# Retimed static schedule for a hand-synchronised Flamingo layer: new unit offsets, per-kind stack semaphores, split bias add, earlier FFN weight load

A Trainium2 kernel in raw Bass, reviewed for correctness before it was run.

## The reference

~~~python
import numpy as np
import jax
import jax.numpy as jnp
def _softmax(x, axis=-1):
    return jax.nn.softmax(x, axis=axis)
def _gelu(x):
    return jax.nn.gelu(x, approximate=True)
def _silu(x):
    return jax.nn.silu(x)
def _sigmoid(x):
    return jax.nn.sigmoid(x)
def _layernorm(x, axis=-1, eps=1e-05):
    m = jnp.mean(x, axis=axis, keepdims=True)
    v = jnp.var(x, axis=axis, keepdims=True)
    return (x - m) / jnp.sqrt(v + eps)
def _scatter_add(tgt, idx, src, axis=0):
    return tgt.at[idx].add(src)
def _segment_sum(src, seg, n):
    return jax.ops.segment_sum(src, seg, n)
kernel_name = 'mk_flamingo_gated_d1_seqx_r4_e5b247'
def setup_inputs(seed: int=0):
    np.random.seed(seed)
    _w = jnp.asarray
    def _rec_inputs():
        import jax
        import jax.numpy as jnp
        _rk = jax.random.key(seed)
        x = -0.0002928 + 1 * jax.random.normal(jax.random.fold_in(_rk, 1), (8, 512, 256), jnp.float32)
        _lenS = 512 - jax.random.randint(jax.random.fold_in(_rk, 7), (8,), 0, max(1, 512 // 4) + 1, jnp.int32)
        _lenS2 = 512 - jax.random.randint(jax.random.fold_in(_rk, 8), (8,), 0, max(1, 512 // 4) + 1, jnp.int32)
        _ctx_512P = jax.random.normal(jax.random.fold_in(_rk, 11), (8, 16, 128), jnp.float32)
        _ctx_512c = jax.random.dirichlet(jax.random.fold_in(_rk, 511), 0.3 * jnp.ones((16,), jnp.float32), (8, 512))
        _ctx_512t = jnp.einsum('bsk,bkd->bsd', _ctx_512c, _ctx_512P)
        _ctx_512t = _ctx_512t * jax.lax.rsqrt(jnp.mean(jnp.square(_ctx_512t)) + 1e-12) * 0.953939
        ctx_512 = 0.00222621 + 0.99962 * (_ctx_512t + 0.3 * jax.random.normal(jax.random.fold_in(_rk, 611), (8, 512, 128), jnp.float32))
        _g = jax.random.normal(jax.random.fold_in(_rk, 9001), (2, 1), jnp.float32)
        _g = jnp.sign(_g) * jnp.maximum(jnp.abs(_g), 1.0) + (_g == 0) * 1.0
        g_xattn = _g[0]
        g_ffn = _g[1]
        return (x, ctx_512, g_xattn, g_ffn)
    x, ctx_512, g_xattn, g_ffn = _rec_inputs()
    def _L0_xattn_setup():
        import jax, jax.numpy as jnp
        import numpy as np
        B, T, TC, C, CC, H = (2, 512, 128, 256, 128, 16)
        D = C // H
        def _heads(t):
            b, l, _ = t.shape
            return t.reshape(b, l, H, D).transpose(0, 2, 1, 3)
        key = jax.random.key(seed)
        ks = jax.random.split(key, 18)
        w = lambda k, i, o: jax.random.normal(k, (i, o), jnp.float32) / np.sqrt(i).astype(np.float32)
        return {'x': jax.random.normal(ks[0], (B, T, C), jnp.float32), 'cross_input': jax.random.normal(ks[1], (B, TC, CC), jnp.float32), 'Wk': w(ks[2], C, C), 'bk': jnp.zeros((C,), jnp.float32), 'Wq': w(ks[3], C, C), 'bq': jnp.zeros((C,), jnp.float32), 'Wv': w(ks[4], C, C), 'bv': jnp.zeros((C,), jnp.float32), 'Wck': w(ks[5], CC, C), 'bck': jnp.zeros((C,), jnp.float32), 'Wcq': w(ks[6], C, C), 'bcq': jnp.zeros((C,), jnp.float32), 'Wcv': w(ks[7], CC, C), 'bcv': jnp.zeros((C,), jnp.float32), 'Wp': w(ks[8], C, C), 'bp': jnp.zeros((C,), jnp.float32)}
    _L0_xattn_all = _L0_xattn_setup()
    _L0_xattn_in = {k: v for k, v in _L0_xattn_all.items() if k in ('Wk', 'bk', 'Wq', 'bq', 'Wv', 'bv', 'Wck', 'bck', 'Wcq', 'bcq', 'Wcv', 'bcv', 'Wp', 'bp')}
    del _L0_xattn_all
    def _L0_ffn_setup():
        import jax, jax.numpy as jnp
        import numpy as np
        B, S, D_MODEL, D_HIDDEN = (4, 512, 256, 1024)
        def act_quant(x):
            scale = 127.0 / jnp.clip(jnp.max(jnp.abs(x), axis=-1, keepdims=True), 1e-05)
            return jnp.clip(jnp.round(x * scale), -128, 127) / scale
        def weight_quant(w):
            scale = 1.0 / jnp.clip(jnp.mean(jnp.abs(w)), 1e-05)
            return jnp.clip(jnp.round(w * scale), -1, 1) / scale
        def bit_linear(x, w):
            xq = x + jax.lax.stop_gradient(act_quant(x) - x)
            wq = w + jax.lax.stop_gradient(weight_quant(w) - w)
            return jnp.einsum('bsd,hd->bsh', xq, wq)
        def depthwise_conv1d(x_bcl, w, b):
            y = jax.lax.conv_general_dilated(x_bcl, w, window_strides=(1,), padding=[(1, 1)], dimension_numbers=('NCH', 'OIH', 'NCH'), feature_group_count=x_bcl.shape[1])
            return y + b[None, :, None]
        key = jax.random.key(seed)
        ks = jax.random.split(key, 5)
        lim1 = 1.0 / np.sqrt(D_MODEL)
        lim2 = 1.0 / np.sqrt(D_HIDDEN)
        limc = 1.0 / np.sqrt(3.0)
        return {'x': jax.random.normal(ks[0], (B, S, D_MODEL), dtype=jnp.float32), 'w1': jax.random.uniform(ks[1], (D_HIDDEN, D_MODEL), jnp.float32, -lim1, lim1), 'conv_w': jax.random.uniform(ks[2], (D_HIDDEN, 1, 3), jnp.float32, -limc, limc), 'conv_b': jax.random.uniform(ks[3], (D_HIDDEN,), jnp.float32, -limc, limc), 'w2': jax.random.uniform(ks[4], (D_MODEL, D_HIDDEN), jnp.float32, -lim2, lim2)}
    _L0_ffn_all = _L0_ffn_setup()
    _L0_ffn_in = {k: v for k, v in _L0_ffn_all.items() if k in ('w1', 'conv_w', 'conv_b', 'w2')}
    del _L0_ffn_all
    return {'x': x, 'ctx_512': ctx_512, 'g_xattn': g_xattn, 'g_ffn': g_ffn, 'L0_xattn_Wk': _L0_xattn_in['Wk'], 'L0_xattn_bk': _L0_xattn_in['bk'], 'L0_xattn_Wq': _L0_xattn_in['Wq'], 'L0_xattn_bq': _L0_xattn_in['bq'], 'L0_xattn_Wv': _L0_xattn_in['Wv'], 'L0_xattn_bv': _L0_xattn_in['bv'], 'L0_xattn_Wck': _L0_xattn_in['Wck'], 'L0_xattn_bck': _L0_xattn_in['bck'], 'L0_xattn_Wcq': _L0_xattn_in['Wcq'], 'L0_xattn_bcq': _L0_xattn_in['bcq'], 'L0_xattn_Wcv': _L0_xattn_in['Wcv'], 'L0_xattn_bcv': _L0_xattn_in['bcv'], 'L0_xattn_Wp': _L0_xattn_in['Wp'], 'L0_xattn_bp': _L0_xattn_in['bp'], 'L0_ffn_w1': _L0_ffn_in['w1'], 'L0_ffn_conv_w': _L0_ffn_in['conv_w'], 'L0_ffn_conv_b': _L0_ffn_in['conv_b'], 'L0_ffn_w2': _L0_ffn_in['w2']}
def reference(x, ctx_512, g_xattn, g_ffn, L0_xattn_Wk, L0_xattn_bk, L0_xattn_Wq, L0_xattn_bq, L0_xattn_Wv, L0_xattn_bv, L0_xattn_Wck, L0_xattn_bck, L0_xattn_Wcq, L0_xattn_bcq, L0_xattn_Wcv, L0_xattn_bcv, L0_xattn_Wp, L0_xattn_bp, L0_ffn_w1, L0_ffn_conv_w, L0_ffn_conv_b, L0_ffn_w2):
    import jax
    import jax.numpy as jnp
    def _L0_xattn_ref(x, cross_input, Wk, bk, Wq, bq, Wv, bv, Wck, bck, Wcq, bcq, Wcv, bcv, Wp, bp):
        import jax, jax.numpy as jnp
        import numpy as np
        B, T, TC, C, CC, H = (2, 512, 128, 256, 128, 16)
        D = C // H
        def _heads(t):
            b, l, _ = t.shape
            return t.reshape(b, l, H, D).transpose(0, 2, 1, 3)
        scale = np.float32(1.0 / np.sqrt(D))
        q = _heads(x @ Wq + bq)
        k = _heads(x @ Wk + bk)
        v = _heads(x @ Wv + bv)
        att = jnp.einsum('bhqd,bhkd->bhqk', q, k) * scale
        causal = jnp.tril(jnp.ones((T, T), bool))
        att = jnp.where(causal[None, None], att, -jnp.inf)
        y = jnp.einsum('bhqk,bhkd->bhqd', jax.nn.softmax(att, axis=-1), v)
        qc = _heads(x @ Wcq + bcq)
        kc = _heads(cross_input @ Wck + bck)
        vc = _heads(cross_input @ Wcv + bcv)
        attc = jnp.einsum('bhqd,bhkd->bhqk', qc, kc) * scale
        y = y + jnp.einsum('bhqk,bhkd->bhqd', jax.nn.softmax(attc, axis=-1), vc)
        y = y.transpose(0, 2, 1, 3).reshape(x.shape[0], T, C)
        return y @ Wp + bp
    def _L0_ffn_ref(x, w1, conv_w, conv_b, w2):
        import jax, jax.numpy as jnp
        import numpy as np
        B, S, D_MODEL, D_HIDDEN = (4, 512, 256, 1024)
        def act_quant(x):
            scale = 127.0 / jnp.clip(jnp.max(jnp.abs(x), axis=-1, keepdims=True), 1e-05)
            return jnp.clip(jnp.round(x * scale), -128, 127) / scale
        def weight_quant(w):
            scale = 1.0 / jnp.clip(jnp.mean(jnp.abs(w)), 1e-05)
            return jnp.clip(jnp.round(w * scale), -1, 1) / scale
        def bit_linear(x, w):
            xq = x + jax.lax.stop_gradient(act_quant(x) - x)
            wq = w + jax.lax.stop_gradient(weight_quant(w) - w)
            return jnp.einsum('bsd,hd->bsh', xq, wq)
        def depthwise_conv1d(x_bcl, w, b):
            y = jax.lax.conv_general_dilated(x_bcl, w, window_strides=(1,), padding=[(1, 1)], dimension_numbers=('NCH', 'OIH', 'NCH'), feature_group_count=x_bcl.shape[1])
            return y + b[None, :, None]
        h = bit_linear(x, w1)
        h = depthwise_conv1d(h.transpose(0, 2, 1), conv_w, conv_b)
        h = h.transpose(0, 2, 1)
        h = jax.nn.silu(h)
        return bit_linear(h, w2)
    x = x + jnp.tanh(g_xattn[0]) * _L0_xattn_ref(_layernorm(x, axis=-1), ctx_512, L0_xattn_Wk, L0_xattn_bk, L0_xattn_Wq, L0_xattn_bq, L0_xattn_Wv, L0_xattn_bv, L0_xattn_Wck, L0_xattn_bck, L0_xattn_Wcq, L0_xattn_bcq, L0_xattn_Wcv, L0_xattn_bcv, L0_xattn_Wp, L0_xattn_bp)
    x = x + jnp.tanh(g_ffn[0]) * _L0_ffn_ref(_layernorm(x, axis=-1), L0_ffn_w1, L0_ffn_conv_w, L0_ffn_conv_b, L0_ffn_w2)
    return x
_drawn_inputs = setup_inputs
def setup_inputs(seed=0):
    import zlib
    import numpy as np
    out = dict(_drawn_inputs(seed))
    spreads = {'L0_xattn_bk': (0.0, 0.8),
     'L0_xattn_bq': (0.0, 0.766),
     'L0_xattn_bv': (0.0, 0.1),
     'L0_xattn_bck': (0.0, 0.8),
     'L0_xattn_bcq': (0.0, 0.503),
     'L0_xattn_bcv': (0.0, 0.1),
     'L0_xattn_bp': (0.0, 0.1)}
    factors = {}
    for name, (base, spread) in spreads.items():
        noise = np.random.default_rng([zlib.crc32(name.encode()), seed]).standard_normal(out[name].shape)
        drawn = base * np.exp(spread * noise) if base else spread * noise
        out[name] = jnp.asarray(drawn.astype(out[name].dtype))
    for name, factor in factors.items():
        out[name] = (out[name] * factor).astype(out[name].dtype)
    return out
~~~

## The kernel before

This version passed the check below.

Parts that the change does not touch are left out, as marked.

~~~python
from contextlib import ExitStack
import concourse.bass as bass
from concourse import mybir
P = 128
B, T, C = 8, 512, 256
CC = 128
H, D = 16, 16
F = 1024
NT = T // P
CH = C // P
HH = H // CH
G, GH = 4, 4
NF = F // P
PARTS = 6
KR = PARTS * D
KS_ROWS = KR + 2
MASKED = -1.0e37
MAGIC = 12582912.0
QMAX = 127.0
EPS = 1e-5
SCALE = 1.0 / D ** 0.5
NEWTON = 4
ALU = mybir.AluOpType
ACT = mybir.ActivationFunctionType
# ... lines 25 to 27 left out
AX = mybir.AxisListType
KINDS = ("q", "k", "qc", "kc")
QUERY = {"q": True, "k": False, "qc": True, "kc": False}
FIRST_BLOCKS = {True: (0, 1, 2), False: (2, 1, 0)}
REPEATS = {True: ((0, 48, 32), (0, 80, 16)), False: ((16, 48, 32), (32, 80, 16))}
MAX_BANKS = []
for _typ in range(2):
    for _t in range(NT):
        _n = {0: 4, 1: 2}.get(_t, 1) if _typ == 0 else 1
        MAX_BANKS += [(_typ, _t, _h, _n) for _h in range(0, GH, _n)]
NMAX = len(MAX_BANKS)
NST = 8
MAXES, ST_BANKS, STEPS = G * NMAX, G * NST * GH, G * NST
NORM_PIECES = 9 + 3 * NEWTON
SLOTS = 3
MAX_SLOTS = 2
MISC = 3
def width(step):
    return T if step >= NT else T - P * step
UNITS = NST * GH
ALL = G * UNITS
AT = dict(w0=22, w1=54, w2=86, w3=117, weigh=1, projection_gap=3, high_lag=2, full_lag=1, values_lag=3, projection_1=121, projection_0=57, load=15, copy_self=19, copy_context=4,
          turn_lag=3, divide_lag=1, y_turn=12, y_copy_lag=1, combine=17, add_lag=2, ffn_norm=22, quantise=33, z_turn=37,
          hidden=41, hidden_gap=5, unscale_lag=1, mid_lag=3, left_lag=6, tanh_lag=8, act_max=85, peak_lag=1, respread_lag=2,
          round_gap=2, round_lag=1, ffn_out=119, norm=35, norm_turn=47, norm_copy_lag=2, shift_lag=1, shift_high_lag=1,
          smooth=25, wpe=12, wdve=29)
AT.update({"projection_1":123})
WINDOWS = (AT["w0"], AT["w1"], AT["w2"], AT["w3"])
WEIGH = AT["weigh"]
MAX_WINDOWS = ((1, 0, WINDOWS[3] - ALL, WINDOWS[0]), (2, 0, WINDOWS[0], WINDOWS[1]), (3, 0, WINDOWS[1], WINDOWS[2]),
               (0, 1, WINDOWS[2], WINDOWS[3]), (1, 1, WINDOWS[3], WINDOWS[0] + ALL))
FILLS = ("norm_turn", "project", "shift", "turn", "y_turn", "combine", "z_turn", "spread", "hidden", "peak", "respread", "ffn_out",
         "abs_total", "weights_turn")
FREES = ("norm_copy", "free_projection", "shift_high", "divide", "y_copy", "add_residual", "z_copy", "spread_copy", "unscale", "peak_take",
         "respread_copy", "result", "abs_mean", "weights_copy")
SMOOTH = ((-1, AT["smooth"]/100), (0, 1-AT["smooth"]/50), (1, AT["smooth"]/100))
def plan(first=False):
    more = [[] for _ in range(ALL)]
    def put(unit, name, ahead, *args):
        if unit >= ALL:
            unit, ahead = unit - ALL, ahead - 1
        more[unit].append((name, ahead, args))
    def projection(unit, ahead, half):
        for n in range(len(KINDS) + 2):
            at = unit + AT["projection_gap"] * n
# ... lines 73 to 88 left out
            put(at + AT["turn_lag"], "turn", 0, g, typ)
            put(at + AT["turn_lag"] + AT["divide_lag"], "divide", 0, g, typ)
    for n in range(2):
        put(AT["y_turn"] + 2 * n, "y_turn", -1, n)
        put(AT["y_turn"] + AT["y_copy_lag"] + 2 * n, "y_copy", -1, n)
        put(AT["combine"] + 2 * n, "combine", -1, n)
        put(AT["combine"] + 1 + 2 * n, "combine_end", -1, n)
        put(AT["combine"] + AT["add_lag"] + 2 * n, "add_residual", -1, n)
    put(25, "residual", 0)
    put(60, "add_bias", 0)
    for n in range(NORM_PIECES):
        put(AT["ffn_norm"] + n // 2, "ffn_norm", -1, n)
    for n in range(7):
        put(AT["quantise"] + n // 2, "quantise", -1, n)
    put(AT["quantise"] + 3, "diagonal", -1)
    put(AT["z_turn"], "z_turn", -1)
    put(AT["z_turn"] + 1, "z_copy", -1)
    put(AT["z_turn"] + 2, "spread", -1)
    put(AT["z_turn"] + 3, "spread_copy", -1)
# ... lines 108 to 152 left out
            put(40 + 3 * n, "weights_copy", 0, n)
    steps = []
    for unit in range(ALL):
        g, s, hh = unit // UNITS, unit % UNITS // GH, unit % GH
        steps += sorted(more[unit], key=lambda step: step[0] in FILLS) + [("attend", 0, (g, s, hh))] + behind[unit]
    return steps
WORK = {"project": (4, 0), "project_end": (4, 0), "combine": (4, 0), "combine_end": (4, 0), "turn": (2, 2), "shift": (2, 0),
        "y_turn": (2, 0), "norm_turn": (2, 0), "z_turn": (2, 0), "spread": (4, 0), "hidden": (2, 0), "peak": (2, 0),
        "respread": (4, 0), "ffn_out": (4, 0), "ffn_out_end": (4, 0), "free_projection": (0, 0), "divide": (0, 2),
        "add_residual": (0, 3), "ffn_norm": (0, 1), "norm": (0, 1), "quantise": (0, 3), "unscale": (0, 3), "silu": (0, 3), "left_tap": (0, 3),
        "act_max": (0, 3), "peak_take": (0, 4), "round": (0, 1.5), "result": (0, 4), "attend": (1, 0), "weigh": (4, 0), "maxima": (AT["wpe"]/10, AT["wdve"]/10)}
def spread_maxima(more):
    load = []
    for unit in range(ALL):
        g, s, hh = unit // UNITS, unit % UNITS // GH, unit % GH
        share = width(s) / T
        both = [share, 0]
        if hh == WEIGH:
            both[0] += 4 * (width(s - 1) / T if s else 1)
        for name, _, args in more[unit]:
# ... lines 173 to 203 left out
NUMBERS = number_uses()
USES = NUMBERS[4, "z_turn", ()] - NUMBERS[3, "z_turn", ()]
def use_of(b, name, *args):
# ... lines 207 to 210 left out
    return n % MISC, b * (USES // MISC) + n // MISC
def run(eng, todo):
    def take(steps, b):
        for name, ahead, args in steps:
# ... lines 215 to 222 left out
    take(iteration(B), B)
def wait(eng, sem, count):
    if not (isinstance(count, int) and count <= 0):
        eng.wait_ge(sem, count)
class Chain:
    def __init__(self, eng, sem, per_batch):
        self.eng, self.sem, self.per = eng, sem, per_batch
    def begin(self, b):
        self.base, self.n = b * self.per, 0
    def add(self, ins):
        ins.then_inc(self.sem, 1)
        self.n += 1
    def settle(self):
# ... lines 236 to 241 left out
def flamingo_layer(nc, x, ctx_in, g_xattn, g_ffn, Wk, bk, Wq, bq, Wv, bv, Wck, bck, Wcq, bcq, Wcv, bcv,
                   Wp, bp, w1, conv_w, conv_b, w2, out):
    with ExitStack() as stack:
        def sb(name, shape, dt=F32):
            return stack.enter_context(nc.sbuf_tensor(name, shape, dt))
        def ps(name, shape, dt=F32):
            return stack.enter_context(nc.psum_tensor(name, shape, dt))
        def sem(name):
            return stack.enter_context(nc.semaphore(name))
        split_dram = nc.dram_tensor("split_parts", (len(KINDS), 3, C, T), BF16).ap()
# ... lines 252 to 257 left out
        W = {k: sb("w_" + k, [P, 1 if k in ("kc", "vc") else CH, C]) for k in ("q", "k", "qc", "kc", "v", "vc", "p")}
# ... lines 259 to 310 left out
        misc = ps("misc", [P, MISC, T])
        weights_in, rows_in, w_raw_in = sem("weights_in"), sem("rows_in"), sem("w_raw_in")
        zeroed, const_ready, ones_rows = sem("zeroed"), sem("const_ready"), sem("ones_rows")
        tanh_done, setup_mm, setup_chain = sem("tanh_done"), sem("setup_mm"), sem("setup_chain")
        w_chain = sem("w_chain")
        x_loaded, c_loaded, norm_chain = sem("x_loaded"), sem("c_loaded"), sem("norm_chain")
        filled, freed = [sem(f"filled{n}") for n in range(MISC)], [sem(f"freed{n}") for n in range(MISC)]
        high_ready, rest_ready, mid_ready, low_ready = sem("high_ready"), sem("rest_ready"), sem("mid_ready"), sem("low_ready")
        parts_out, blocks_in = [sem(f"parts_out{n}") for n in range(2)], [sem(f"blocks_in{n}") for n in range(2)]
        stacks_in = [sem(f"stacks_in{h}") for h in range(CH)]
        max_full, max_done = sem("max_full"), sem("max_done")
        shift_high, shift_ready = sem("shift_high"), sem("shift_ready")
        shifts_in = [sem(f"shifts_in{g}") for g in range(G)]
        st_full, probs_ready, pv_done = sem("st_full"), sem("probs_ready"), sem("pv_done")
        y_copied, rec_ready, y_ready = sem("y_copied"), sem("rec_ready"), sem("y_ready")
        res_loaded, res_ready = sem("res_loaded"), sem("res_ready")
        ffn_chain, zq_ready, diag_ready = sem("ffn_chain"), sem("zq_ready"), sem("diag_ready")
        mid_tap, right_tap, two_taps, all_taps = sem("mid_tap"), sem("right_tap"), sem("two_taps"), sem("all_taps")
        tanh_ready, act2_ready, act_max_ready = sem("tanh_ready"), sem("act2_ready"), sem("act_max_ready")
        max_chain, rediag_ready = sem("max_chain"), sem("rediag_ready")
        scaled_ready, hq_ready, out_done = sem("scaled_ready"), sem("hq_ready"), sem("out_done")
        ROOT_STEPS = NT + 10 + 3 * NEWTON
        NORM_CHAIN = ROOT_STEPS + NT
        FFN_CHAIN = ROOT_STEPS + NT + 5 + NT
        MAX_CHAIN = 4
        SETUP_CHAIN = 5
        W_CHAIN = 10
        DMAS_OF_SETUP = 13
# ... lines 339 to 349 left out
        def wait_bank(pe, b, step, after=()):
            bank, before = use_of(b, *step)
            wait_all_freed(pe, b, [other for other in after if use_of(b, *other)[0] != bank])
            wait(pe, freed[bank], before)
        def fill(ins, b, *step):
            ins.then_inc(filled[use_of(b, *step)[0]], 1)
# ... lines 356 to 359 left out
        def _(sp):
            for n, v in enumerate((bv, bcv, bp)):
                sp.dma_start(rows[:, n * C:(n + 1) * C], v.rearrange("(a n) -> a n", a=1)).then_inc(rows_in, 16)
            for n, v in enumerate((g_xattn, g_ffn)):
                sp.dma_start(rows[:, 3 * C + n:3 * C + n + 1], v.rearrange("(a n) -> a n", a=1)).then_inc(rows_in, 16)
            for k, w in (("q", Wq), ("k", Wk), ("qc", Wcq), ("kc", Wck), ("v", Wv), ("vc", Wcv), ("p", Wp)):
                sp.dma_start(W[k][:, :, :], w.rearrange("(a p) n -> p a n", p=P)).then_inc(weights_in, 16)
            for k, v in (("q", bq), ("k", bk), ("qc", bcq), ("kc", bck)):
                sp.dma_start(bias[k][:, :], v.rearrange("(a p) -> p a", p=P), allow_slow_non_contiguous=True).then_inc(weights_in, 16)
            sp.dma_start(conv_taps[:, :, :], conv_w.rearrange("(i p) o c -> p i (o c)", p=P)).then_inc(weights_in, 16)
            sp.dma_start(conv_bias[:, :], conv_b.rearrange("(i p) -> p i", p=P), allow_slow_non_contiguous=True).then_inc(weights_in, 16)
            def weights(b, n):
                if n == 0:
                    sp.dma_start(w_raw[0].rearrange("p (i n) -> p i n", n=C), w1.rearrange("(i p) n -> p i n", p=P)).then_inc(w_raw_in, 16)
                    sp.dma_start(w_raw[1].rearrange("p (i n) -> p i n", n=F), w2.rearrange("(i p) n -> p i n", p=P)).then_inc(w_raw_in, 16)
            def load(b):
                if not isinstance(b, int) or b > 0:
                    wait_filled(sp, b - 1, "norm_turn", CH)
                sp.dma_start(x_in[:, :, :], x[b].rearrange("(t p) c -> p t c", p=P)).then_inc(x_loaded, 16)
                sp.dma_start(c_in[:, :, :], ctx_in[b].rearrange("(t p) c -> p t c", p=P)).then_inc(c_loaded, 16)
            def halves(b, half, n):
                return b * len(KINDS) + (half * len(KINDS) + n) // 2
            def parts_to_dram(b, half, n):
                sp.wait_ge(low_ready, b * 2 * len(KINDS) + half * len(KINDS) + n + 1)
                sp.dma_start(split_dram[n, :, half * P:(half + 1) * P, :].rearrange("a p t -> p a t"),
                             parts[:, n % 2, :, :]).then_inc(parts_out[n % 2], 16)
            def blocks(b, half, n):
                kind = KINDS[n]
                sp.wait_ge(parts_out[n % 2], (halves(b, half, n) + 1) * 16)
                if n == 0 and (not isinstance(b, int) or b > 0):
                    sp.wait_ge(st_full, ((b - 1) * STEPS + 2 * (half + 1) * NST) * GH)
                by_depth = split_dram[n, :, half * P:(half + 1) * P, :].rearrange("a (h d) t -> a d h t", d=D)
                for place, part in enumerate(FIRST_BLOCKS[QUERY[kind]]):
                    sp.dma_start(stacks[kind][place * D:(place + 1) * D, half * HH:(half + 1) * HH, :],
                                 by_depth[part]).then_inc(blocks_in[n % 2], 16)
            def repeats(b, half, n):
                kind, heads = KINDS[n], slice(half * HH, (half + 1) * HH)
                sp.wait_ge(blocks_in[n % 2], (halves(b, half, n) + 1) * 48)
                for fr, to, cnt in REPEATS[QUERY[kind]]:
                    sp.dma_start(stacks[kind][to:to + cnt, heads, :],
                                 stacks[kind][fr:fr + cnt, heads, :]).then_inc(stacks_in[half], 16)
            def shift_low(b, g):
                sp.wait_ge(shift_ready, b * G + g + 1)
                for n, kind in enumerate(("q", "qc")):
                    for part in range(2):
                        sp.dma_start(stacks[kind][KR + part:KR + part + 1, g * GH:(g + 1) * GH, :],
                                     shifts[n * GH:(n + 1) * GH, part, :]).then_inc(shifts_in[g], 16)
            def residual(b):
                if not isinstance(b, int) or b > 0:
                    wait_freed(sp, b - 1, "combine", 1)
                sp.dma_start(x_res[:, :, :], x[b].rearrange("(t p) c -> p t c", p=P)).then_inc(res_loaded, 16)
            def store(b, n):
                wait_freed(sp, b, "ffn_out", n)
                sp.dma_start(out[b].rearrange("(t p) c -> p t c", p=P)[:, 2 * n:2 * n + 2, :],
                             x_mid[:, 2 * n:2 * n + 2, :]).then_inc(out_done, 16)
            run(sp, dict(weights=weights, load=load, parts_out=parts_to_dram, blocks=blocks, repeats=repeats, shift_low=shift_low,
                         residual=residual, store=store))
            sp.wait_ge(out_done, B * 32)
        @block.gpsimd
        def _(pool):
            for m in (ident, ident_bf, mask_q, mask_k):
                pool.memset(m[:, :], 0.0).then_inc(zeroed, 1)
            pool.memset(zero[:, :], 0.0).then_inc(zeroed, 1)
            pool.memset(ones[:, :], 1.0).then_inc(const_ready, 1)
            pool.memset(val[:, :, :, :, D:D + 1], 1.0).then_inc(const_ready, 1)
# ... lines 425 to 435 left out
            for kind in ("k", "kc"):
                pool.memset(stacks[kind][KR:KS_ROWS, :, :], 1.0).then_inc(ones_rows, 1)
            def rest_of(b, half, n):
                if n >= len(KINDS):
                    return
                nth = b * 2 * len(KINDS) + half * len(KINDS) + n
                slot = rest[:, n % 2, :]
                pool.wait_ge(high_ready, nth + 1)
                wait_freed(pool, b, "project", half, n)
                pool.tensor_tensor(slot, slot, parts[:, n % 2, 0, :], ALU.subtract).then_inc(rest_ready, 1)
                pool.wait_ge(rest_ready, nth + 1)
                pool.tensor_tensor(parts[:, n % 2, 1, :], slot, zero[:, :].to_broadcast([P, T]), ALU.add).then_inc(mid_ready, 1)
                pool.wait_ge(mid_ready, nth + 1)
                pool.tensor_tensor(parts[:, n % 2, 2, :], slot, parts[:, n % 2, 1, :], ALU.subtract).then_inc(low_ready, 1)
            def shift_low(b, g):
                pool.wait_ge(shift_high, b * G + g + 1)
                wait_freed(pool, b, "shift", g)
                pool.tensor_tensor(shifts[:, 1, :], shifts_full[:, :], shifts[:, 0, :], ALU.subtract).then_inc(shift_ready, 1)
            def add_bias(b):
                pool.wait_ge(res_loaded, (b + 1) * 16)
                for t in range(NT):
                    pool.tensor_tensor(x_res[:, t, :], x_res[:, t, :], bp_all[:, :], ALU.add).then_inc(res_ready, 1)
            def add_right(b, i):
                tap = taps[:, i % SLOTS, :]
                pool.wait_ge(right_tap, b * NF + i + 1)
                pool.tensor_tensor(tap, tap, right[:, i % 2, :], ALU.add).then_inc(two_taps, 1)
            def diagonals(factors):
                return pool.tensor_tensor(diag[:, :, :], ident[:, :].unsqueeze(1).to_broadcast([P, NT, P]),
                                          factors.unsqueeze(2).to_broadcast([P, NT, P]), ALU.mult)
            def diagonal(b):
                pool.wait_ge(ffn_chain, (b + 1) * FFN_CHAIN)
# ... lines 467 to 470 left out
            def divide(b, g, typ):
                if typ == 1:
                    wait_all_freed(pool, b, [("turn", g, 0), ("turn", g, 1)])
                    both = y_self[:, :, g * GH:(g + 1) * GH, :]
                    pool.tensor_tensor(both, both, y_ctx[:, :, :, :], ALU.add).then_inc(y_ready, 1)
            def scale(b, i):
                if i == 0:
                    wait_freed(pool, b, "respread")
                wait(pool, hq_ready, b * NF + max(0, i - 1))
                pool.tensor_tensor(scaled[:, i % 2, :], act2[:, i, :], rescale[:, :], ALU.mult).then_inc(scaled_ready, 1)
            run(pool, dict(add_bias=add_bias, add_right=add_right, diagonal=diagonal, rediagonal=rediagonal,
                           rest=rest_of, shift_low=shift_low, divide=divide, scale=scale))
        @block.scalar
        def _(act):
# ... lines 485 to 487 left out
            def norm_copy(b, a):
                wait_filled(act, b, "norm_turn", a)
                free(act.activation(xT[:, a, :], bank_of(b, "norm_turn", a), ACT.Copy), b, "norm_turn", a)
            def high(b, half, n):
                if n < len(KINDS):
                    wait_filled(act, b, "project", half, n)
                    wait(act, parts_out[n % 2], (b * len(KINDS) + (half * len(KINDS) + n) // 2) * 16)
                    bank, biases = bank_of(b, "project", half, n), bias[KINDS[n]][:, half:half + 1]
                    act.activation(parts[:, n % 2, 0, :], bank, ACT.Identity, bias=biases).then_inc(high_ready, 1)
# ... lines 497 to 500 left out
            def shift_high_of(b, g):
                wait_filled(act, b, "shift", g)
                wait(act, shifts_in[(g - 1) % G], 64 * (b + (1 if g else 0)))
                bank = bank_of(b, "shift", g)[0:2 * GH, :]
                act.activation(shifts[:, 0, :], bank, ACT.Copy).then_inc(shift_high, 1)
                free(act.activation(shifts_full[:, :], bank, ACT.Copy), b, "shift", g)
            def copy_y(b, g, typ):
                act.wait_ge(pv_done, b * STEPS + g * NST + (typ + 1) * NT)
                if g:
                    wait_filled(act, b, "turn", g - 1, typ)
                elif not isinstance(b, int) or b > 0:
                    wait_filled(act, b - 1, "turn", G - 1, typ)
                act.activation(y_raw[:, typ, :], ps_y[:, :], ACT.Copy).then_inc(y_copied, 1)
            def attend(b, g, s, hh):
                w = width(s)
                step = b * STEPS + g * NST + s
                if hh == 0:
                    wait(act, pv_done, step - 1)
                act.wait_ge(st_full, step * GH + hh + 1)
                act.activation(probs[:, s % 2, hh, 0:w], ps_st[:, hh % 2, 0:w], ACT.Exp,
                               scale=SCALE).then_inc(probs_ready, 1)
            def y_copy(b, n):
                wait_filled(act, b, "y_turn", n)
                free(act.activation(yT[:, :, 2 * n * P:2 * (n + 1) * P], bank_of(b, "y_turn", n).rearrange("p (a c) -> p a c", a=CH),
                                    ACT.Copy), b, "y_turn", n)
            def z_copy(b):
                wait_filled(act, b, "z_turn")
                free(act.activation(zqT[:, :, :], bank_of(b, "z_turn").bitcast(BF16).rearrange("p (a t) -> p a t", a=CH),
                                    ACT.Copy), b, "z_turn")
# ... lines 530 to 549 left out
        def _(dve):
# ... lines 551 to 582 left out
            def abs_mean(b):
                wait_filled(dve, b, "abs_total")
                w_making.link(dve.tensor_scalar(w_mean[:, :], bank_of(b, "abs_total")[:, 0:2], 1.0 / (F * C), EPS, ALU.mult, ALU.max))
                free(dve.reciprocal(w_scale[:, :], w_mean[:, :]), b, "abs_total")
                wait_freed(dve, b, "abs_total")
            def weights_copy(b, n):
                wait_filled(dve, b, "weights_turn", n)
                bank = bank_of(b, "weights_turn", n).bitcast(BF16)
                if n < CH:
# ... lines 592 to 595 left out
            def normalise(chain, piece, b, src, dst):
# ... lines 597 to 627 left out
                if piece >= NORM_PIECES - 2:
                    for t in range(NT)[::2] if piece == NORM_PIECES - 2 else range(NT)[1::2]:
                        chain.add(dve.tensor_scalar(dst[:, t, :], src[:, t, :], mean[:, t:t + 1], guess[:, t:t + 1],
                                                    ALU.subtract, ALU.mult))
            def norm(b, piece):
                if piece == 0:
                    dve.wait_ge(x_loaded, (b + 1) * 16)
# ... lines 635 to 637 left out
            def values(b, half, n):
                if n >= len(KINDS):
                    typ = n - len(KINDS)
                    wait_filled(dve, b, "project", half, n)
                    heads = slice(half * HH, (half + 1) * HH)
                    row = bv_all[:, typ, half * P:(half + 1) * P].rearrange("p (h d) -> p h d", d=D)
# ... lines 644 to 646 left out
            def maxima_of(b, g, lo, hi):
                if lo == 0:
                    if g >= 2:
                        wait_filled(dve, b, "shift", g - 2)
                    elif not isinstance(b, int) or b > 0:
                        wait_filled(dve, b - 1, "shift", g + 2)
                for k in range(lo, hi):
                    typ, t, h0, n = MAX_BANKS[k]
                    w = (t + 1) * P if typ == 0 else T
                    dve.wait_ge(max_full, b * MAXES + g * NMAX + k + 1)
                    src = ps_max[:, (g * NMAX + k) % MAX_SLOTS, 0:n * w].rearrange("p (h w) -> p h w", h=n)
                    dve.tensor_reduce(maxima[:, g % 2, t, typ * GH + h0:typ * GH + h0 + n], src, AX.X, ALU.max,
                                      negate=True).then_inc(max_done, 1)
            def divide(b, g, typ):
                wait_filled(dve, b, "turn", g, typ)
                sums = bank_of(b, "turn", g, typ).rearrange("p (t h d) -> p t h d", t=NT, h=GH)
                dve.reciprocal(y_rec[:, typ, :, :], sums[:, :, :, D]).then_inc(rec_ready, 1)
                dve.wait_ge(rec_ready, b * 2 * G + 2 * g + typ + 1)
                if typ == 0:
                    dst = y_self[:, :, g * GH:(g + 1) * GH, :]
                else:
                    dst = y_ctx[:, :, :, :]
                    wait(dve, y_ready, b * G + g)
                free(dve.tensor_tensor(dst, sums[:, :, :, 0:D], y_rec[:, typ, :, :].unsqueeze(3).to_broadcast([P, NT, GH, D]),
                                       ALU.mult), b, "turn", g, typ)
            def add_residual(b, n):
                if n == 0:
                    dve.wait_ge(res_ready, (b + 1) * NT)
                    wait(dve, out_done, b * 32)
                wait_filled(dve, b, "combine", n)
                free(dve.tensor_tensor(x_mid[:, 2 * n:2 * n + 2, :], bank_of(b, "combine", n).rearrange("p (t c) -> p t c", t=2),
                                       x_res[:, 2 * n:2 * n + 2, :], ALU.add), b, "combine", n)
            def ffn_norm(b, piece):
                if piece == 0:
                    wait_all_freed(dve, b, [("combine", 0), ("combine", 1)])
                normalise(ffning, piece, b, x_mid, z)
            def quantise(b, piece):
                amax, scale, unsc = (tok[:, n, :] for n in range(3))
                if piece < 6:
# ... lines 686 to 702 left out
            def unscale_of(b, i):
                if i == 0:
                    wait_freed(dve, b, "spread")
                wait_filled(dve, b, "hidden", i)
                wait(dve, all_taps, b * NF + max(0, i - 1))
                free(dve.tensor_tensor(hid[:, i % 2, 1:T + 1], bank_of(b, "hidden", i), unscale[:, :], ALU.mult), b, "hidden", i)
            def left_tap(b, i):
                tap = taps[:, i % SLOTS, :]
                dve.wait_ge(two_taps, b * NF + i + 1)
                dve.scalar_tensor_tensor(tap, hid[:, i % 2, 0:T], conv_taps[:, i, 0:1], tap, ALU.mult, ALU.add).then_inc(all_taps, 1)
            def silu(b, i):
                dve.wait_ge(tanh_ready, b * NF + i + 1)
                dve.scalar_tensor_tensor(act2[:, i, :], act2[:, i, :], 1.0, taps[:, i % SLOTS, :], ALU.add, ALU.mult).then_inc(act2_ready, 1)
            def act_max_of(b, n):
                dve.wait_ge(act2_ready, (b + 1) * NF)
                part = slice(n * P // 2, (n + 1) * P // 2)
                dve.tensor_reduce(act_max[:, part], act2[:, :, part].rearrange("p i t -> p t i"), AX.X, ALU.max,
                                  apply_absolute_value=True).then_inc(act_max_ready, 1)
            def peak_take(b):
                wait_filled(dve, b, "peak")
                amax, scale, factor = (tok[:, n, :] for n in range(3, 6))
                free(dve.tensor_reduce(amax, bank_of(b, "peak").rearrange("p (t c) -> p t c", t=NT), AX.X, ALU.max), b, "peak")
                wait_freed(dve, b, "peak")
                rescaling.begin(b)
                rescaling.link(dve.tensor_scalar(amax, amax, 2 * EPS, None, ALU.max))
# ... lines 728 to 731 left out
            def round_(b, i):
                dve.wait_ge(scaled_ready, b * NF + i + 1)
                dve.tensor_scalar(hq[i], scaled[:, i % 2, :], MAGIC, MAGIC, ALU.add, ALU.subtract).then_inc(hq_ready, 1)
            def result(b, n):
                wait_filled(dve, b, "ffn_out", n)
                bank = bank_of(b, "ffn_out", n)
                for tt in range(2):
# ... lines 739 to 747 left out
        def _(pe):
# ... lines 749 to 755 left out
            pe.wait_ge(ones_rows, 2)
            def abs_total(b):
                pe.wait_ge(w_chain, 2)
                wait_bank(pe, b, ("abs_total",))
                fill(pe.matmul(bank_of(b, "abs_total")[:, 0:2], ones[:, :], abs_sums[:, :], start=True, stop=True), b, "abs_total")
            def weights_turn(b, n):
                pe.wait_ge(w_chain, W_CHAIN)
                wait_bank(pe, b, ("weights_turn", n))
                rows_of = w_tern[n // CH].rearrange("p (i n) -> p i n", n=C) if n < CH else w_tern[1].rearrange("p (m n) -> p m n", n=F)
                for i in range(NF):
                    src = rows_of[:, i, n * P:(n + 1) * P] if n < CH else rows_of[:, n - CH, i * P:(i + 1) * P]
                    mm = pe.transpose(bank_of(b, "weights_turn", n).bitcast(BF16)[:, i * P:(i + 1) * P], src, ident_bf[:, :])
                fill(mm, b, "weights_turn", n)
            def norm_turn(b, a):
                if a == 0:
                    pe.wait_ge(norm_chain, (b + 1) * NORM_CHAIN)
                elif a == CH:
                    pe.wait_ge(c_loaded, (b + 1) * 16)
                wait_bank(pe, b, ("norm_turn", a))
                for t in range(NT):
                    src = x_in[:, t, a * P:(a + 1) * P] if a < CH else c_in[:, t, :]
                    mm = pe.transpose(bank_of(b, "norm_turn", a)[:, t * P:(t + 1) * P], src, ident[:, :])
                fill(mm, b, "norm_turn", a)
            def project(b, half, n):
                wait_bank(pe, b, ("project", half, n), after=[("norm_turn", a) for a in range(CH + 1)] if half == n == 0 else ())
                project_part(b, half, n, 0)
            def project_end(b, half, n):
# ... lines 783 to 792 left out
                        mm = pe.matmul(bank, w[:, 0, cols], xT[:, CH, :], start=True, stop=True)
                else:
                    w, srcs = (W["v"], [0, 1]) if n == len(KINDS) else (W["vc"], [2])
                    for t in (2 * part, 2 * part + 1):
                        for a, src in enumerate(srcs):
                            mm = pe.matmul(bank[:, t * P:(t + 1) * P], xT[:, src, t * P:(t + 1) * P], w[:, a, cols],
                                           start=(a == 0), stop=(a == len(srcs) - 1))
                return mm
            def maxima_of(b, g, lo, hi):
                if g % 2 == 0 and lo == 0:
                    pe.wait_ge(stacks_in[g // 2], (b + 1) * 2 * len(KINDS) * 16)
                for k in range(lo, hi):
                    typ, t, h0, n = MAX_BANKS[k]
                    w = (t + 1) * P if typ == 0 else T
                    nth = g * NMAX + k
                    wait(pe, max_done, b * MAXES + nth - MAX_SLOTS + 1)
                    q, key = (stacks["q"], stacks["k"]) if typ == 0 else (stacks["qc"], stacks["kc"])
                    for h in range(n):
                        head = g * GH + h0 + h
                        o = ps_max[:, nth % MAX_SLOTS, h * w:(h + 1) * w]
                        mm = pe.matmul(o, q[0:KR, head, t * P:(t + 1) * P], key[0:KR, head, 0:w], start=True, stop=(typ == 1))
                        if typ == 0:
                            mm = pe.matmul(o[:, w - P:w], ident_bf[:, :], mask_q[:, :], start=False, stop=True)
                    mm.then_inc(max_full, 1)
            def shift(b, g):
                pe.wait_ge(max_done, b * MAXES + (g + 1) * NMAX)
                wait_bank(pe, b, ("shift", g))
                bank = bank_of(b, "shift", g)
                for t in range(NT):
                    mm = pe.transpose(bank[0:2 * GH, t * P:(t + 1) * P], maxima[:, g % 2, t, :], ident[:, :])
                fill(mm, b, "shift", g)
            def weigh(b, g, s):
                j, typ = s % NT, s // NT
                w = width(s)
                step = b * STEPS + g * NST + s
                pe.wait_ge(probs_ready, (step + 1) * GH)
                if j == 0:
                    wait(pe, y_copied, b * 2 * G + 2 * g + typ)
                for hh in range(GH):
                    mm = pe.matmul(ps_y[32 * hh:32 * hh + D + 1, T - w:T], val[:, typ, j, g * GH + hh, :],
                                   probs[:, s % 2, hh, 0:w], start=(j == 0), stop=(j == NT - 1), skip_group_check=True)
                mm.then_inc(pv_done, 1)
            def attend(b, g, s, hh):
                j, typ = s % NT, s // NT
                w = width(s)
                if s == hh == 0:
                    pe.wait_ge(shifts_in[g], (b + 1) * 64)
                    wait_all_freed(pe, b, [("project", g // 2, n) for n in (len(KINDS), len(KINDS) + 1)])
                q, key = (stacks["q"], stacks["k"]) if typ == 0 else (stacks["qc"], stacks["kc"])
                head = g * GH + hh
                wait(pe, probs_ready, (b * STEPS + g * NST + s) * GH + hh - 1)
                o = ps_st[:, hh % 2, 0:w]
                mm = pe.matmul(o, key[0:KS_ROWS, head, j * P:(j + 1) * P], q[0:KS_ROWS, head, T - w:T],
# ... lines 846 to 851 left out
            def finish(b, g):
                weigh(b, g, NST - 1)
            def turn(b, g, typ):
                pe.wait_ge(y_copied, b * 2 * G + 2 * g + typ + 1)
                wait_bank(pe, b, ("turn", g, typ))
                bank = bank_of(b, "turn", g, typ)
                for t in range(NT):
                    mm = pe.transpose(bank[:, t * P:(t + 1) * P], y_raw[:, typ, t * P:(t + 1) * P], ident[:, :])
                fill(mm, b, "turn", g, typ)
            def y_turn(b, n):
                pe.wait_ge(y_ready, (b + 1) * G)
                wait_bank(pe, b, ("y_turn", n))
                y, bank = y_self[:, :, :, :].rearrange("p t h d -> p t (h d)"), bank_of(b, "y_turn", n)
                for a in range(CH):
# ... lines 866 to 868 left out
                fill(mm, b, "y_turn", n)
            def combine(b, n):
                wait_bank(pe, b, ("combine", n), after=[("y_turn", n)])
                combine_part(b, n, 0)
            def combine_end(b, n):
                fill(combine_part(b, n, 1), b, "combine", n)
            def combine_part(b, n, tt):
# ... lines 876 to 879 left out
                return mm
            def z_turn(b):
                pe.wait_ge(zq_ready, b + 1)
                wait_bank(pe, b, ("z_turn",))
                bank = bank_of(b, "z_turn").bitcast(BF16)
                for a in range(CH):
# ... lines 886 to 928 left out
_INS = ["x", "ctx_512", "g_xattn", "g_ffn", "L0_xattn_Wk", "L0_xattn_bk", "L0_xattn_Wq", "L0_xattn_bq",
# ... lines 930 to 932 left out
_OUTS = [((B, T, C), "float32")]
def kernel(**inputs):
# ... lines 935 to 940 left out
    for name in _INS:
        a = _np.ascontiguousarray(inputs[name])
        arrays[f"in_{name}_dram"] = a
        args.append(nc.dram_tensor(f"in_{name}_dram", a.shape, _mybir.dt.from_np(a.dtype), kind="ExternalInput").ap())
    for i, (shape, dtype) in enumerate(_OUTS):
        dt = _mybir.dt.from_np(_np.dtype(dtype))
        args.append(nc.dram_tensor(f"out_{i}_dram", shape, dt, kind="ExternalOutput").ap())
# ... lines 948 to 951 left out
~~~

## The change

The change tidies the schedule table and moves several stages so that the engines wait less on one another. The second projection half starts at unit 126, the FFN chain is repacked with `hidden_gap` 4, and the residual bias add is cut into four pool steps from unit 31. `stacks_in` is split by attention kind, so the row maxima of self attention can start before the context stacks have arrived. The raw FFN weights are now fetched directly after the first batch's inputs, and constants that no longer need a name are folded in.

~~~diff
--- before.py
+++ after.py
@@ -36,32 +36,36 @@
         _n = {0: 4, 1: 2}.get(_t, 1) if _typ == 0 else 1
         MAX_BANKS += [(_typ, _t, _h, _n) for _h in range(0, GH, _n)]
 NMAX = len(MAX_BANKS)
 NST = 8
-MAXES, ST_BANKS, STEPS = G * NMAX, G * NST * GH, G * NST
+STEPS = G * NST
 NORM_PIECES = 9 + 3 * NEWTON
 SLOTS = 3
 MAX_SLOTS = 2
 MISC = 3
 def width(step):
     return T if step >= NT else T - P * step
 UNITS = NST * GH
 ALL = G * UNITS
-AT = dict(w0=22, w1=54, w2=86, w3=117, weigh=1, projection_gap=3, high_lag=2, full_lag=1, values_lag=3, projection_1=121, projection_0=57, load=15, copy_self=19, copy_context=4,
-          turn_lag=3, divide_lag=1, y_turn=12, y_copy_lag=1, combine=17, add_lag=2, ffn_norm=22, quantise=33, z_turn=37,
-          hidden=41, hidden_gap=5, unscale_lag=1, mid_lag=3, left_lag=6, tanh_lag=8, act_max=85, peak_lag=1, respread_lag=2,
-          round_gap=2, round_lag=1, ffn_out=119, norm=35, norm_turn=47, norm_copy_lag=2, shift_lag=1, shift_high_lag=1,
-          smooth=25, wpe=12, wdve=29)
-AT.update({"projection_1":123})
+AT = {
+    "w0": 22, "w1": 54, "w2": 86, "w3": 117,
+    "weigh": 1,
+    "projection_gap": 3, "high_lag": 2, "full_lag": 1, "values_lag": 3, "projection_1": 126, "projection_0": 57,
+    "load": 15, "add_bias": 31, "norm": 35, "norm_turn": 47, "norm_copy_lag": 2,
+    "copy_self": 19, "copy_context": 4, "turn_lag": 3, "divide_lag": 1, "shift_lag": 1, "shift_high_lag": 1,
+    "y_turn": 12, "y_copy_lag": 1, "combine": 17, "add_lag": 3,
+    "ffn_norm": 22, "quantise": 32, "z_turn": 41, "hidden": 44, "hidden_gap": 4, "unscale_lag": 1, "mid_lag": 2,
+    "left_lag": 7, "tanh_lag": 8, "act_max": 86, "peak_lag": 1, "respread_lag": 2, "round_gap": 2,
+    "round_lag": 1, "ffn_out": 119,
+}
 WINDOWS = (AT["w0"], AT["w1"], AT["w2"], AT["w3"])
 WEIGH = AT["weigh"]
 MAX_WINDOWS = ((1, 0, WINDOWS[3] - ALL, WINDOWS[0]), (2, 0, WINDOWS[0], WINDOWS[1]), (3, 0, WINDOWS[1], WINDOWS[2]),
                (0, 1, WINDOWS[2], WINDOWS[3]), (1, 1, WINDOWS[3], WINDOWS[0] + ALL))
-FILLS = ("norm_turn", "project", "shift", "turn", "y_turn", "combine", "z_turn", "spread", "hidden", "peak", "respread", "ffn_out",
-         "abs_total", "weights_turn")
+FILLS = ("norm_turn", "project", "shift", "turn", "y_turn", "combine", "z_turn", "spread", "hidden",
+         "peak", "respread", "ffn_out", "abs_total", "weights_turn")
 FREES = ("norm_copy", "free_projection", "shift_high", "divide", "y_copy", "add_residual", "z_copy", "spread_copy", "unscale", "peak_take",
          "respread_copy", "result", "abs_mean", "weights_copy")
-SMOOTH = ((-1, AT["smooth"]/100), (0, 1-AT["smooth"]/50), (1, AT["smooth"]/100))
 def plan(first=False):
     more = [[] for _ in range(ALL)]
     def put(unit, name, ahead, *args):
         if unit >= ALL:
@@ -94,9 +98,10 @@
         put(AT["combine"] + 2 * n, "combine", -1, n)
         put(AT["combine"] + 1 + 2 * n, "combine_end", -1, n)
         put(AT["combine"] + AT["add_lag"] + 2 * n, "add_residual", -1, n)
     put(25, "residual", 0)
-    put(60, "add_bias", 0)
+    for t in range(NT):
+        put(AT["add_bias"] + 2 * t, "add_bias", 0, t)
     for n in range(NORM_PIECES):
         put(AT["ffn_norm"] + n // 2, "ffn_norm", -1, n)
     for n in range(7):
         put(AT["quantise"] + n // 2, "quantise", -1, n)
@@ -158,10 +163,12 @@
     return steps
 WORK = {"project": (4, 0), "project_end": (4, 0), "combine": (4, 0), "combine_end": (4, 0), "turn": (2, 2), "shift": (2, 0),
         "y_turn": (2, 0), "norm_turn": (2, 0), "z_turn": (2, 0), "spread": (4, 0), "hidden": (2, 0), "peak": (2, 0),
         "respread": (4, 0), "ffn_out": (4, 0), "ffn_out_end": (4, 0), "free_projection": (0, 0), "divide": (0, 2),
-        "add_residual": (0, 3), "ffn_norm": (0, 1), "norm": (0, 1), "quantise": (0, 3), "unscale": (0, 3), "silu": (0, 3), "left_tap": (0, 3),
-        "act_max": (0, 3), "peak_take": (0, 4), "round": (0, 1.5), "result": (0, 4), "attend": (1, 0), "weigh": (4, 0), "maxima": (AT["wpe"]/10, AT["wdve"]/10)}
+        "add_residual": (0, 3), "ffn_norm": (0, 1), "norm": (0, 1), "quantise": (0, 3), "unscale": (0, 3),
+        "silu": (0, 3), "left_tap": (0, 3),
+        "act_max": (0, 3), "peak_take": (0, 4), "round": (0, 1.5), "result": (0, 4), "attend": (1, 0), "weigh": (4, 0), "maxima": (0.9, 2.9)}
+SMOOTH = ((-1, 0.25), (0, 0.5), (1, 0.25))
 def spread_maxima(more):
     load = []
     for unit in range(ALL):
         g, s, hh = unit // UNITS, unit % UNITS // GH, unit % GH
@@ -316,9 +323,9 @@
         x_loaded, c_loaded, norm_chain = sem("x_loaded"), sem("c_loaded"), sem("norm_chain")
         filled, freed = [sem(f"filled{n}") for n in range(MISC)], [sem(f"freed{n}") for n in range(MISC)]
         high_ready, rest_ready, mid_ready, low_ready = sem("high_ready"), sem("rest_ready"), sem("mid_ready"), sem("low_ready")
         parts_out, blocks_in = [sem(f"parts_out{n}") for n in range(2)], [sem(f"blocks_in{n}") for n in range(2)]
-        stacks_in = [sem(f"stacks_in{h}") for h in range(CH)]
+        stacks_in = [[sem(f"stacks_in{h}_{typ}") for typ in range(2)] for h in range(CH)]
         max_full, max_done = sem("max_full"), sem("max_done")
         shift_high, shift_ready = sem("shift_high"), sem("shift_ready")
         shifts_in = [sem(f"shifts_in{g}") for g in range(G)]
         st_full, probs_ready, pv_done = sem("st_full"), sem("probs_ready"), sem("pv_done")
@@ -367,17 +374,16 @@
             for k, v in (("q", bq), ("k", bk), ("qc", bcq), ("kc", bck)):
                 sp.dma_start(bias[k][:, :], v.rearrange("(a p) -> p a", p=P), allow_slow_non_contiguous=True).then_inc(weights_in, 16)
             sp.dma_start(conv_taps[:, :, :], conv_w.rearrange("(i p) o c -> p i (o c)", p=P)).then_inc(weights_in, 16)
             sp.dma_start(conv_bias[:, :], conv_b.rearrange("(i p) -> p i", p=P), allow_slow_non_contiguous=True).then_inc(weights_in, 16)
-            def weights(b, n):
-                if n == 0:
-                    sp.dma_start(w_raw[0].rearrange("p (i n) -> p i n", n=C), w1.rearrange("(i p) n -> p i n", p=P)).then_inc(w_raw_in, 16)
-                    sp.dma_start(w_raw[1].rearrange("p (i n) -> p i n", n=F), w2.rearrange("(i p) n -> p i n", p=P)).then_inc(w_raw_in, 16)
             def load(b):
                 if not isinstance(b, int) or b > 0:
                     wait_filled(sp, b - 1, "norm_turn", CH)
                 sp.dma_start(x_in[:, :, :], x[b].rearrange("(t p) c -> p t c", p=P)).then_inc(x_loaded, 16)
                 sp.dma_start(c_in[:, :, :], ctx_in[b].rearrange("(t p) c -> p t c", p=P)).then_inc(c_loaded, 16)
+                if isinstance(b, int) and b == 0:
+                    sp.dma_start(w_raw[0].rearrange("p (i n) -> p i n", n=C), w1.rearrange("(i p) n -> p i n", p=P)).then_inc(w_raw_in, 16)
+                    sp.dma_start(w_raw[1].rearrange("p (i n) -> p i n", n=F), w2.rearrange("(i p) n -> p i n", p=P)).then_inc(w_raw_in, 16)
             def halves(b, half, n):
                 return b * len(KINDS) + (half * len(KINDS) + n) // 2
             def parts_to_dram(b, half, n):
                 sp.wait_ge(low_ready, b * 2 * len(KINDS) + half * len(KINDS) + n + 1)
@@ -396,9 +402,9 @@
                 kind, heads = KINDS[n], slice(half * HH, (half + 1) * HH)
                 sp.wait_ge(blocks_in[n % 2], (halves(b, half, n) + 1) * 48)
                 for fr, to, cnt in REPEATS[QUERY[kind]]:
                     sp.dma_start(stacks[kind][to:to + cnt, heads, :],
-                                 stacks[kind][fr:fr + cnt, heads, :]).then_inc(stacks_in[half], 16)
+                                 stacks[kind][fr:fr + cnt, heads, :]).then_inc(stacks_in[half][n // 2], 16)
             def shift_low(b, g):
                 sp.wait_ge(shift_ready, b * G + g + 1)
                 for n, kind in enumerate(("q", "qc")):
                     for part in range(2):
@@ -411,9 +417,9 @@
             def store(b, n):
                 wait_freed(sp, b, "ffn_out", n)
                 sp.dma_start(out[b].rearrange("(t p) c -> p t c", p=P)[:, 2 * n:2 * n + 2, :],
                              x_mid[:, 2 * n:2 * n + 2, :]).then_inc(out_done, 16)
-            run(sp, dict(weights=weights, load=load, parts_out=parts_to_dram, blocks=blocks, repeats=repeats, shift_low=shift_low,
+            run(sp, dict(load=load, parts_out=parts_to_dram, blocks=blocks, repeats=repeats, shift_low=shift_low,
                          residual=residual, store=store))
             sp.wait_ge(out_done, B * 32)
         @block.gpsimd
         def _(pool):
@@ -450,12 +456,11 @@
             def shift_low(b, g):
                 pool.wait_ge(shift_high, b * G + g + 1)
                 wait_freed(pool, b, "shift", g)
                 pool.tensor_tensor(shifts[:, 1, :], shifts_full[:, :], shifts[:, 0, :], ALU.subtract).then_inc(shift_ready, 1)
-            def add_bias(b):
+            def add_bias(b, t):
                 pool.wait_ge(res_loaded, (b + 1) * 16)
-                for t in range(NT):
-                    pool.tensor_tensor(x_res[:, t, :], x_res[:, t, :], bp_all[:, :], ALU.add).then_inc(res_ready, 1)
+                pool.tensor_tensor(x_res[:, t, :], x_res[:, t, :], bp_all[:, :], ALU.add).then_inc(res_ready, 1)
             def add_right(b, i):
                 tap = taps[:, i % SLOTS, :]
                 pool.wait_ge(right_tap, b * NF + i + 1)
                 pool.tensor_tensor(tap, tap, right[:, i % 2, :], ALU.add).then_inc(two_taps, 1)
@@ -652,9 +657,9 @@
                         wait_filled(dve, b - 1, "shift", g + 2)
                 for k in range(lo, hi):
                     typ, t, h0, n = MAX_BANKS[k]
                     w = (t + 1) * P if typ == 0 else T
-                    dve.wait_ge(max_full, b * MAXES + g * NMAX + k + 1)
+                    dve.wait_ge(max_full, b * G * NMAX + g * NMAX + k + 1)
                     src = ps_max[:, (g * NMAX + k) % MAX_SLOTS, 0:n * w].rearrange("p (h w) -> p h w", h=n)
                     dve.tensor_reduce(maxima[:, g % 2, t, typ * GH + h0:typ * GH + h0 + n], src, AX.X, ALU.max,
                                       negate=True).then_inc(max_done, 1)
             def divide(b, g, typ):
@@ -798,15 +803,15 @@
                             mm = pe.matmul(bank[:, t * P:(t + 1) * P], xT[:, src, t * P:(t + 1) * P], w[:, a, cols],
                                            start=(a == 0), stop=(a == len(srcs) - 1))
                 return mm
             def maxima_of(b, g, lo, hi):
-                if g % 2 == 0 and lo == 0:
-                    pe.wait_ge(stacks_in[g // 2], (b + 1) * 2 * len(KINDS) * 16)
                 for k in range(lo, hi):
                     typ, t, h0, n = MAX_BANKS[k]
                     w = (t + 1) * P if typ == 0 else T
                     nth = g * NMAX + k
-                    wait(pe, max_done, b * MAXES + nth - MAX_SLOTS + 1)
+                    if g % 2 == 0 and (k == 0 or typ > MAX_BANKS[k - 1][0]):
+                        pe.wait_ge(stacks_in[g // 2][typ], (b + 1) * len(KINDS) * 16)
+                    wait(pe, max_done, b * G * NMAX + nth - MAX_SLOTS + 1)
                     q, key = (stacks["q"], stacks["k"]) if typ == 0 else (stacks["qc"], stacks["kc"])
                     for h in range(n):
                         head = g * GH + h0 + h
                         o = ps_max[:, nth % MAX_SLOTS, h * w:(h + 1) * w]
@@ -814,9 +819,9 @@
                         if typ == 0:
                             mm = pe.matmul(o[:, w - P:w], ident_bf[:, :], mask_q[:, :], start=False, stop=True)
                     mm.then_inc(max_full, 1)
             def shift(b, g):
-                pe.wait_ge(max_done, b * MAXES + (g + 1) * NMAX)
+                pe.wait_ge(max_done, b * G * NMAX + (g + 1) * NMAX)
                 wait_bank(pe, b, ("shift", g))
                 bank = bank_of(b, "shift", g)
                 for t in range(NT):
                     mm = pe.transpose(bank[0:2 * GH, t * P:(t + 1) * P], maxima[:, g % 2, t, :], ident[:, :])
~~~

## The check

The check is the build for the chip, then a run in the instruction-level simulator with its race detector on. The run must end, and the outputs must be finite and agree with the reference within bounds. The ways it can end:

A. it passes
B. a data race: two accesses to the same memory (SBUF, PSUM or DRAM) that nothing orders, a PSUM bank conflict among them
C. a semaphore race: a wait that different increments can meet, or an increment or clear that is not ordered with a wait and can change what the wait sees
D. deadlock or hang: instructions wait on each other for ever, whether the build finds the cycle, the simulator stops, or the run times out
E. NaN or inf turns up in an output or on the way
F. wrong values: finite, but they differ from the reference by more than the check allows
G. a read of memory that was never written or still holds another tile's data, or an access out of bounds
H. the build refuses the kernel: no space, an operand or instruction that the hardware rules do not allow, or a check of the builder such as low-precision accumulation
I. the chip stops the program with an error

## The review, before the run

The waits on the misc banks are counted from the plan; the others are fixed formulas of batch and step index, or setup constants. A retime is safe if each wait refers to something earlier in plan order, the increments keep the order that the counts assume, no later increment can stand in for a counted one, and each buffer reuse still has its semaphore chain.

**stacks_in.** `repeats` increments `stacks_in[half][n // 2]`. `KINDS` is q, k, qc, kc, so type 0 gets q and k, and type 1 gets qc and kc. Each kind issues two DMAs, so a batch adds 2·2·16 = 64, and the wait is `(b + 1) * len(KINDS) * 16` = 64(b+1). It needs all four DMAs, so no partial mix can satisfy it.
- `MAX_BANKS` has 1+2+4+4 = 11 type-0 entries, then 16 of type 1. The test `typ > MAX_BANKS[k - 1][0]` fires at k = 11 even when a chunk starts there.
- Odd g uses the same half, and PE has already waited. `attend` comes behind `shift`, which follows all maxima of its group.
- Next-batch increments cannot come early, because `blocks` waits on `st_full` of the old batch.

**Second projection half.** It starts at 126, so fills fall at 126, 1, 4, 7, 10, 13. Group 2's maxima begin at 22 and need only q and k there, projected at 126 and 1. The context wait comes eleven banks later. Both are plan-earlier, so no cycle appears.

**Misc PSUM banks.** There are three banks in rotation. A fill needs the use three earlier to be freed earlier in the plan. Frees are assumed three units after `project` and one after `turn`.
- Units 10–23: project 10 (free 13), y_turn 12 (13), project 13 (16), y_turn 14 (15), combine 17 (20), combine 19 (22), turn 22, shift 23. The tight pairs hold: y_turn 14 needs 13, combine 19 needs 16, shift 23 needs 20.
- Units 39–45: turn 39, z_turn 41 (42), spread 43 (44), hidden 44. Hidden needs turn's free at 40.
- Units 56–72: hidden at 56, 60, 64, 68, 72 between projections at 57…72. The tightest is the second fill at 72, which needs the values step at 72; non-fills sort first within a unit.
- The per-batch use count stays 45, divisible by `MISC`.

**add_residual and ffn_norm.** With `add_lag` 3, `add_residual` 1 and `ffn_norm` 0 share unit 22, both on dve. `ffn_norm` waits on both combine frees, so the reverse order would hang. The sort is stable and `add_residual` is put first. Quantise 0 shares unit 32 with the last norm piece and is also put later.

**x_res.** The `residual` DMA is at 25, after the add at 22, and waits on combine 1's free. Four `add_bias` steps at 31, 33, 35, 37 each wait on `res_loaded`. They give four `res_ready` increments, matching `(b + 1) * NT`.

**FFN rings.** `unscale` i is at 4i+1 and needs `left_tap` i−2 at 4i−1, so dve order holds. That `all_taps` wait also covers `right` and act's reads of `hid`, through `two_taps`. For a three-slot tap, silu i−3 falls near 4i−3 and mid i at 4i+2. The last silu is near 81, before `act_max` at 86.

**Names and counts.** `b * G * NMAX` equals the old `b * MAXES`. The new `SMOOTH` equals the old values. The only keys dropped from `AT` are smooth, wpe and wdve. Two extra semaphores bring the kernel to roughly 64 of the 256 on the core, of which some are reserved. The `maxima` weight change only moves chunk boundaries, and numerics are untouched.

**Least trusted: `w_raw`.** Its DMA now issues in `load(0)`, before sp has waited on any other engine. Previously it appears to have been issued later, in the first trip's plan. If `w_raw` shared bytes with anything memset during setup, nothing would order the two. Its two 2048-wide fp32 pieces match the size of `act2`, which only the FFN uses, one trip later; no visible memset touches it. The allocation itself is among the omitted lines. Consumers still use `w_raw_in`, and `weights_in` still has 13 setup DMAs.

Chances: A 86, B 4, C 2, D 4, E 0.5, F 1, G 1, H 1, I 0.5.

Forecast: A.

## The result

The version passed the check.

## Why

The check settles that the version passes in the simulator. The lines below are the likely reasons, read from the printed code; where a `put` is left out, its unit is taken from the names in `AT`.

**Stack semaphores.** `repeats` now signals `stacks_in[half][n // 2]`. With `KINDS` in the order q, k, qc, kc, index 0 collects q and k, and index 1 collects qc and kc. Each kind issues two DMAs of 16, so each semaphore gains 64 per batch. PE waits for `(b + 1) * len(KINDS) * 16`, which is 64(b+1), so it needs every DMA of that pair. Increments of the next batch cannot stand in: `blocks` waits at `n == 0` for `st_full` of the old batch, and sp runs in order behind that wait.

- The condition sits inside the loop over `k`. `MAX_BANKS` holds 11 entries of type 0, so the second wait fires at `k == 11` wherever a chunk begins.
- Not run: keeping the old total of 128(b+1). In code order PE's first maxima come before the attends of batch 0. The increments beyond 64 belong to batch 1, behind a `blocks` wait on `st_full` from those attends. PE would wait for sp and sp for PE.
- Not run: indexing by `n % 2`. The totals would still be 64, but the wait of type 0 would count the repeats of q and qc and not those of k.

**Residual and FFN norm.** With `combine` 17 and `add_lag` 3, `add_residual` falls at units 20 and 22, and `ffn_norm` piece 0 also at 22. Both run on dve, and piece 0 waits for both combine banks to be freed. `add_residual` is put first, neither name is in `FILLS`, and `sorted` is stable, so the free comes first. Not run: `add_lag` 4 would put the second add at 23, behind a dve wait that only this add can satisfy.

**Bias add.** There are four steps, at 31, 33, 35 and 37, each adding one to `res_ready`. That gives the four per batch which `(b + 1) * NT` expects. Each step waits on `res_loaded`. The `residual` DMA at 25 follows the last add at 22 and, after batch 0, waits for combine 1 to be freed.

**Misc banks.** Fills rotate over three banks, so each needs the use three earlier to be freed. Two fills fall at unit 72. With a turn at 71, the second needs the bank of the projection at 69, which the values step frees at 72 if `values_lag` counts from the projection. Steps outside `FILLS` sort first within a unit. The 45 uses that recur in every batch are divisible by `MISC`, so a step keeps its bank from one steady trip to the next.

**FFN ring.** If the lags count from `hidden`, unscale i is at 45 + 4i and left tap i at 51 + 4i. Unscale i waits for taps up to i−2, at 43 + 4i, which dve reaches earlier.

**Raw weights.** `load` fetches them only under `isinstance(b, int) and b == 0`, so they are read once. The outputs agree with the reference.

**Not settled.** The allocation of `w_raw`, the waits on `w_raw_in`, the middle of `plan` and most of `spread_maxima` are left out. One pass does not show which margin was closest, nor whether the new schedule is faster.

## On a chip

The simulator pass does not show the gain in time, nor behaviour under real DMA completion order. The Trainium skill's page "DMA: Bandwidth & Descriptors" says engines finish a DMA independently and only the full count means that all data landed. The code's wait for the whole 64 per batch agrees with that, but no chip run is shown.

## The review in hindsight

The forecast was right. The deciding step was the count for the split semaphore: two kinds, two DMAs each, 64 against `(b + 1) * len(KINDS) * 16`, joined with the `st_full` gate that keeps the next batch's increments away. The second strong step was seeing that `add_residual` and `ffn_norm` share unit 22 and that the put order decides between progress and a hang.

At least one sentence claimed more than the printed lines carry: "Consumers still use `w_raw_in`". The waits on that semaphore are among the lines left out, so this was an inference. The review did say that the allocation of `w_raw` was not visible, and it placed its least trust there, which was fair: it is a moved access whose ordering cannot be closed from the printed text.

## What to carry to other kernels

When one semaphore is split into several, recount the increments per semaphore and per trip, check which producers land on which index, and find the wait that stops the next trip's increments from standing in for missing ones. A correct total with the wrong grouping can still race. When a static schedule is retimed, look for two steps of one engine that now share a slot, and check that the one which signals is emitted before the one which waits. When a step is cut into pieces, check that the pieces still sum to the count its consumer expects.
